# A change to a kernel

A Trainium2 kernel in raw Bass. Each change is traced through the code before it is run; then its result is given, and at the end why.

## The inputs

From the reference program:

~~~python
kernel_name = 'mk_macaron_d2_jaxref_r8_35ed95'
~~~

The reference program's inputs, by name, type and shape:

~~~text
L0_attn_x: float32 [8, 256, 256]
L0_attn_w_qkv: float32 [256, 768]
L0_attn_w_proj: float32 [256, 256]
L0_ffn_w1: float32 [1024, 256]
L0_ffn_b1: float32 [1024]
L0_ffn_w2: float32 [256, 1024]
L0_ffn_b2: float32 [256]
L1_attn_w_qkv: float32 [256, 768]
L1_attn_w_g: float32 [256, 256]
L1_attn_w_proj: float32 [256, 256]
L1_attn_gn_weight: float32 [256]
L1_attn_gn_bias: float32 [256]
L1_ffn_gate_w: float32 [626, 256]
L1_ffn_gate_b: float32 [626]
L1_ffn_vector_pool: float32 [625, 33, 256]
~~~

## The kernel

This version passes the check below. Parts that the changes do not touch are left out, as marked.

~~~python
from contextlib import ExitStack
import concourse.bass as bass
import numpy as np
from concourse import mybir
P = 128
NB, T, D = 8, 256, 256
H, HD = 16, 16
F = 1024
NV, NL, LAYER = 625, 33, 16
KT = D // P
TT = T // P
FT = F // P
NS = NV + 1
NSH = NS // 2
LN_EPS = 1e-5
QUANT_EPS = 1e-8
PAIRS = H // 2
# ... lines 18 to 26 left out
AX = mybir.AxisListType
RMAX = bass.bass_isa.ReduceOp.max
RADD = bass.bass_isa.ReduceOp.add
XN_SCALE = 1024.0
GELU_SCALE = 2.0 ** 14
# ... lines 32 to 62 left out
        e, part, d = row // 64, (row % 64) // HD, row % HD
# ... lines 64 to 75 left out
def macaron_kernel(nc, a, out, schedule=SCHEDULE):
    ctx = ExitStack()
    with ctx:
        def sb(name, shape, dt=F32):
            return ctx.enter_context(nc.sbuf_tensor(name, shape, dt))
        def sem(name):
            return ctx.enter_context(nc.semaphore(name))
        def part(arena, start, shape, dt=F32):
            n = int(np.prod(shape)) * (2 if dt in (F16, BF16) else 4) // 4
            v = arena[:, start // 4:start // 4 + n]
            if dt != F32:
                v = v.bitcast(dt)
            names = "abcde"[:len(shape)]
            return v.rearrange(f"p ({' '.join(names)}) -> p {' '.join(names)}",
                               **{c: s for c, s in zip(names, shape)})
# ... lines 91 to 106 left out
        wg = sb("wg", [P, KT, D])
# ... lines 108 to 110 left out
        gateb = sb("gateb", [P, NS], BF16)
        b1s = sb("b1s", [P, FT])
        b2h = sb("b2h", [P, D])
# ... lines 114 to 119 left out
        vaug = sb("vaug", [P, 2, TT, H, 32])
        kst = sb("kst", [P, NB * PAIRS * 2 * T // 2])
        qst = sb("qst", [P, NB * PAIRS * T // 2])
        late = sb("late", [P, NB * TT * D])
        work = sb("work", [P, 4096])
        kstack = part(kst, 0, [NB, PAIRS, 2, T], F16)
        qstack = part(qst, 0, [NB, PAIRS, T], F16)
        hf = part(qst, 0, [2, FT, T])
        hh = part(qst, 16384, [2, FT, T], F16)
        hl = part(qst, 24576, [2, FT, T], F16)
        w1raw = part(kst, 0, [KT, F])
# ... lines 131 to 139 stand in the diff
        xl = part(late, 10240, [2, KT, T], F16)
        minus = part(late, 12288, [H, P], F16)
        silug = part(late, 0, [NB * TT, D])
        gatew = (part(vouts, 0, [KT, NS]), part(late, 0, [KT, NS]))
        turn1 = part(work, 0, [2, KT, T])
# ... lines 145 to 150 stand in the diff
        mrest = part(table, 4352, [TT, H])
        mparts = sb("mparts", [P, 2, TT, 3, H], BF16)
        mT = sb("mT", [P, 2, T], BF16)
        recip = part(table, 4608, [H])
# ... lines 155 to 157 left out
        scores = part(work, 0, [TT, NS])
        repl = part(work, 8192, [2, TT, D])
# ... lines 160 to 162 left out
        keep = sb("keep", [P, 2, 2, TT])
        saved = sb("saved", [P, 2, TT])
        kept_by = sb("kept_by", [P, TT])
        kept_scale = sb("kept_scale", [P, 2, TT])
        kept_shift = sb("kept_shift", [P, 2, TT])
        def sc(i):
            return small[:, i:i + 1]
        H_SCALE, Y_SCALE, S_SCALE = 0, 1, (2, 3)
        ps = ctx.enter_context(nc.psum_tensor("ps", [P, 8, 512], F32))
        def bank(i, *shape):
            v = ps[:, i, :]
            if not shape:
                return v
            names = "abcd"[:len(shape)]
# ... lines 177 to 188 stand in the diff
        xl_ready, h_done, gelu_done, hh_done, hl_done, y_done, bias_added = (
            sem(n) for n in ("xl_ready", "h_done", "gelu_done", "hh_done", "hl_done", "y_done", "bias_added"))
        projected, multiplied, roped, rh_ready, rl_ready, picked, stacked_act, stacked_dve = (
            sem(n) for n in ("projected", "multiplied", "roped", "rh_ready", "rl_ready", "picked",
                             "stacked_act", "stacked_dve"))
        vg_done, vg_kept = sem("vg_done"), sem("vg_kept")
        s_done, max_done, m_step, m_ready, m_turned, mT_ready, st_done, exp_done = (
            sem(n) for n in ("s_done", "max_done", "m_step", "m_ready", "m_turned", "mT_ready", "st_done", "exp_done"))
        vaug_ready, pv_done, o_kept, o_turned, recip_done, normed = (
            sem(n) for n in ("vaug_ready", "pv_done", "o_kept", "o_turned", "recip_done", "normed"))
        rs_done, masked, copied, centre_step, centred, squared, rooted, scaled, gate_step, gated = (
            sem(n) for n in ("rs_done", "masked", "copied", "centre_step", "centred", "squared",
                             "rooted", "scaled", "gate_step", "gated"))
        out_copied, out_turned, oT_ready, out_done = (sem(n) for n in ("out_copied", "out_turned", "oT_ready", "out_done"))
        sc_done, sc_kept, top_step, index_ready, keep_ready, keep_step, keep_added = (
            sem(n) for n in ("sc_done", "sc_kept", "top_step", "index_ready", "keep_ready", "keep_step", "keep_added"))
        gathered = [sem("gathered0"), sem("gathered1")]
        stored = sem("stored")
        from_one = (o_turned, y_done, keep_added, x_ready, picked, normed, hl_done, hh_done, gated, centred)
        def wait(eng, s, value):
            if not (isinstance(value, int) and value <= 0):
# ... lines 210 to 227 left out
        def following(b):
            return not isinstance(b, int) or b + 1 < NB
        def present(b):
            return not isinstance(b, int) or b < NB
        def preceding(b):
            return not isinstance(b, int) or b >= 1
        def tiles(b):
            return bass.ds(b * TT, TT)
        def tile(b, j):
            return bass.ds(b * TT + j, 1)
# ... lines 238 to 241 left out
            return [(n, NORM_OF[n, i]) for n, i in later if (n, i) in NORM_OF]
        block = ctx.enter_context(nc.Block())
        @block.sync
        def _(sp):
# ... lines 246 to 254 stand in the diff
            sp.dma_start(x[:, TT:, :], x_d[:, TT:, :]).then_inc(in_rest, 16)
            for dst, name in ((picks[:].bitcast(F16), "c_pick"),
                              (minus.rearrange("p a b -> p (a b)"), "c_minus"),
                              (three[:], "c_three")):
                sp.dma_start(dst, a[name]).then_inc(in_const, 16)
            def attention_weights(r):
                if r == 1:
                    wait(sp, x_ready, 2 * NB)
                s = (in_att, in_att1)[r]
                sp.dma_start(wqkv[:], a[f"L{r}_attn_w_qkv"].rearrange("(k p) n -> p k n", p=P)).then_inc(s, 16)
                sp.dma_start(wproj[:], a[f"L{r}_attn_w_proj"].rearrange("(k p) n -> p k n", p=P)).then_inc(s, 16)
# ... lines 266 to 276 stand in the diff
                sp.dma_start(gnw, a["L1_attn_gn_weight"].partition_broadcast(P)).then_inc(in_gn, 16)
                sp.dma_start(gnb, a["L1_attn_gn_bias"].partition_broadcast(P)).then_inc(in_gn, 16)
                sp.dma_start(causal, a["c_causal"]).then_inc(in_gn, 16)
            if ("gate", 1) in schedule:
                wait(sp, gated, NB)
                sp.dma_start(gatew[1], gatew_d).then_inc(in_gatew, 16)
            last = UPDATE_OF[schedule[-1]]
            out_d = out.rearrange("b (j p) d -> p (b j) d", p=P)
            with sp.Fori(0, NB) as b:
                wait(sp, x_ready, b + (last * NB + 1))
                sp.dma_start(out_d[:, tiles(b), :], x[:, tiles(b), :]).then_inc(stored, 16)
            sp.wait_ge(stored, 16 * NB)
        @block.tensor
        def _(pe):
# ... lines 291 to 299 left out
                    turn(l * NB, 0)
            def ffn(r):
                l, u = NORM_OF["ffn", r], UPDATE_OF["ffn", r]
                def up(b, p):
# ... lines 304 to 312 stand in the diff
                            for i, (k, xx) in enumerate((k, xx) for k in range(KT) for xx in (xh, xl)):
                                m = nc.tensor.matmul(bank(1 + q, 2, T)[:, f2, :], w1q[:, k, ft * P:(ft + 1) * P],
                                                     xx[:, p, k, :], start=(i == 0), stop=(i == 2 * KT - 1))
# ... lines 316 to 325 stand in the diff
                                for hx in (hh, hl):
                                    m = nc.tensor.matmul(bank(5 + j)[:, 0:D], hx[:, p, ft, j * P:(j + 1) * P], w2q[:, ft, :],
                                                         start=(ft == 0 and hx is hh), stop=(ft == FT - 1 and hx is hl))
# ... lines 329 to 331 left out
                def step(b, p, h):
                    if present(b):
# ... lines 334 to 338 left out
                    if preceding(b):
                        down(b - 1, 1 - p)
                pipeline(pe, step)
            def project(r):
                l = NORM_OF["project", r]
                pe.wait_ge(att_scaled, r + 1)
# ... lines 345 to 351 stand in the diff
                    for i, (w, c0) in enumerate(((wqkv, 0), (wrot, 0), (wqkv, D), (wrot, D))):
                        wait(pe, multiplied, n * 4 + (i - 3))
                        for c in range(KT):
# ... lines 355 to 378 left out
                def step(b, p, h):
                    if present(b):
# ... lines 381 to 383 left out
                    if preceding(b):
                        stacks(b - 1, 1 - p)
                    if present(b):
                        if r == 0:
                            if isinstance(b, int) and b == 0:
                                wait(pe, x_ready, NB)
                            tokens(wqkv, 2 * D, b, p)
                        else:
                            tokens(wqkv, 2 * D, b * 2 + NB, p)
                            tokens(wg, 0, b * 2 + (NB + 1), p)
# ... lines 394 to 410 left out
            def values(b, p, q, r):
# ... lines 412 to 414 left out
                for j in range(TT):
                    if r == 0:
                        wait(pe, exp_done, b * 8 + (2 * q + j + 1))
                    for g in range(4):
                        h = 4 * q + g
                        cols = slice(0, T) if r == 0 or j == 0 else slice(P, T)
# ... lines 421 to 424 left out
            def attend():
# ... lines 426 to 448 left out
                def scores_T(b, p, q, j, half):
# ... lines 450 to 453 left out
                    for g in (2 * half, 2 * half + 1):
                        pair, e = (4 * q + g) // 2, g % 2
                        dst = bank(2 + 2 * j + g // 2, 2, T)[:, g % 2, :]
# ... lines 457 to 565 left out
            def gate(r):
                l = NORM_OF["gate", r]
                if r == 0:
                    pe.wait_ge(gate_bias_set, 1)
                pe.wait_ge(in_gatew, 16 * (r + 1))
                if r == 1:
                    wait(pe, x_ready, UPDATE_OF["gate", r] * NB)
                def step(b, p, h):
                    if present(b):
                        n = b + r * NB
                        wait(pe, xT_ready, b + (l * NB + 1))
                        for j in range(TT):
                            wait(pe, sc_kept, n * 2 + (j - 1))
                            for half in range(2):
                                dst = bank(1 + 2 * j + half)[:, 0:NSH]
                                cols = slice(half * NSH, (half + 1) * NSH)
                                for k in range(KT):
                                    nc.tensor.matmul(dst, xT[:, p, k, j * P:(j + 1) * P], gatew[r][:, k, cols],
                                                     start=(k == 0), stop=False)
                                m = nc.tensor.matmul(dst, three[:], gateb[:, cols], start=False, stop=True)
# ... lines 586 to 591 left out
            pe.wait_ge(constants_set, 1)
# ... lines 593 to 607 left out
        def _(act):
# ... lines 609 to 618 left out
            def ffn(r):
                l = NORM_OF["ffn", r]
                def gelu(b, p):
# ... lines 622 to 624 left out
                    for q in range(FT // 2):
                        wait(act, h_done, n * 4 + (q + 1))
                        for f2 in range(2):
                            ft = 2 * q + f2
                            m = nc.scalar.activation(hf[:, p, ft, :], bank(1 + q, 2, T)[:, f2, :], ACT.Gelu,
                                                     bias=b1s[:, ft:ft + 1], scale=1.0 / XN_SCALE)
                        m.then_inc(gelu_done, 1)
                def step(b, p, h):
                    if present(b):
                        gelu(b, p)
                    else:
                        keep_next("ffn", r)
                    if following(b):
                        parts(b + (l * NB + 1), 1 - p)
                pipeline(act, step)
# ... lines 640 to 646 stand in the diff
                    wait(act, picked, n * 8 - 8)
                    nc.scalar.activation(rh[:, p], turn1, ACT.Copy).then_inc(rh_ready, 1)
                def stacks(b):
                    n = b + r * NB
                    for s in range(8):
                        which, pair = s // 4, 2 * (s % 4)
                        wait(act, picked, n * 8 + (s + 1))
                        if which == 0:
                            m = nc.scalar.activation(qstack[:, bass.ds(b, 1), pair:pair + 2, :], bank(6 + s % 2, 2, T), ACT.Copy)
                        else:
                            m = nc.scalar.activation(kstack[0:64, bass.ds(b, 1), pair:pair + 2, 0, :],
                                                     bank(6 + s % 2, 2, T)[0:64], ACT.Copy)
                        m.then_inc(stacked_act, 1)
                def keep(dst, func, b, m0):
                    wait(act, vg_done, m0 + 1)
                    nc.scalar.activation(dst[:, tiles(b), :], bank(5, TT, D), func).then_inc(vg_kept, 1)
                def step(b, p, h):
                    if following(b):
                        keep_turned(b + (l * NB + 1), 1 - p)
                    if preceding(b):
                        stacks(b - 1)
                    if present(b):
# ... lines 669 to 675 left out
            def keep_heads(b, p, q, r):
# ... lines 677 to 682 left out
                else:
                    m = nc.scalar.activation(oT[:, p, q, :], bank(6)[:, 0:T], ACT.Copy, scale=sc(S_SCALE[1]))
                m.then_inc(o_kept, 1)
            def attend():
                def keep_max(b, p):
                    wait(act, m_turned, b + 1)
                    nc.scalar.activation(mT[0:3 * H, p, :], bank(7)[0:3 * H, :].bitcast(BF16)[:, 0:T], ACT.Copy).then_inc(mT_ready, 1)
                def exps(b, q, tile_of=range(TT)):
                    for j in tile_of:
                        wait(act, st_done, b * 8 + (2 * q + j + 1))
                        wait(act, pv_done, b * QUADS + (q - 1))
                        nc.scalar.activation(probs[:, q % 2, j], ps[:, 2 + 2 * j:4 + 2 * j, :].rearrange("p a (b n) -> p (a b) n", b=2),
                                             ACT.Exp, scale=sc(S_SCALE[0])).then_inc(exp_done, 1)
                keep_max(0, 0)
                def step(b, p, h):
                    if present(b):
                        exps(b, 0)
                    if preceding(b):
                        keep_heads(b - 1, 1 - p, 3, 0)
                    if present(b):
# ... lines 703 to 710 left out
                    if present(b):
                        exps(b, 3, (1,))
                pipeline(act, step)
            def retain():
# ... lines 715 to 724 left out
                def step(b, p, h):
                    if present(b):
                        past(b, 0)
                    if preceding(b):
                        keep_heads(b - 1, 1 - p, 3, 1)
                    if present(b):
                        past(b, 1)
                        keep_heads(b, p, 0, 1)
                    if preceding(b):
                        square(b - 1, 1 - p, 0)
                    if present(b):
                        past(b, 2)
                        keep_heads(b, p, 1, 1)
                    if preceding(b):
                        square(b - 1, 1 - p, 1)
                    if present(b):
                        past(b, 3)
                        keep_heads(b, p, 2, 1)
                    if preceding(b):
                        root_of_variance(b - 1)
                nc.scalar.activation(sc(29), ident[:, 0:1], ACT.Sqrt)
                pipeline(act, step)
            def output(r):
# ... lines 748 to 751 left out
                def step(b, p, h):
                    if following(b):
                        keep_out(b + 1, 1 - p)
                    elif present(b):
                        keep_next("output", r)
                pipeline(act, step)
            def gate(r):
# ... lines 759 to 766 left out
                def step(b, p, h):
                    if present(b):
                        n = b + r * NB
                        for j in range(TT):
# ... lines 771 to 776 left out
                            if j == 0 and preceding(b):
                                keeping(b - 1, 1 - p)
                    else:
                        keeping(b - 1, 1 - p)
                        keep_next("gate", r)
# ... lines 782 to 792 stand in the diff
                elif name == "project":
                    project(r)
                elif name == "attend":
                    attend()
# ... lines 797 to 803 left out
        def _(dve):
            V = nc.vector
            count = [0]
            def link(ins):
                count[0] += 1
                ins.then_inc(setup_dve, 1)
# ... lines 810 to 841 stand in the diff
                link(V.tensor_tensor(gbhi[:, 2, :], gbrest, gbhi[:, 1, :], ALU.subtract))
                link(V.tensor_scalar(gateb[:], gbhi[:, 0, :], ident[:, 0:1], None, ALU.mult))
                for i in (1, 2):
                    ins = V.scalar_tensor_tensor(out=gateb[:], in0=gbhi[:, i, :], scalar=ident[:, i:i + 1], in1=gateb[:],
                                                 op0=ALU.mult, op1=ALU.add)
                    if i == 1:
                        link(ins)
                ins.then_inc(gate_bias_set, 1)
            def attention_setup(r):
                dve.wait_ge((in_att, in_att1)[r], 16 * 4)
                V.tensor_reduce(sc(22), wqkv[:, :, 0:2 * D], AX.XY, ALU.max, apply_absolute_value=True).then_inc(maxed, 1)
                for k in range(KT):
                    V.tensor_scalar(wrot[:, k, 0:2 * D:2], wqkv[:, k, 1:2 * D:2], -1.0, None, ALU.mult)
                    V.tensor_copy(wrot[:, k, 1:2 * D:2], wqkv[:, k, 0:2 * D:2])
                dve.wait_ge(spread, 4 + r)
                link(V.tensor_scalar(sc(24), sc(23), 1e-30, None, ALU.max))
                power_below(sc(25), sc(24))
                link(V.reciprocal(sc(26), sc(25)))
                link(V.tensor_scalar(sc(27), sc(26), QK_SCALE[r], None, ALU.mult))
                link(V.tensor_scalar(sc(28), sc(25), 1.0 / QK_SCALE[r], None, ALU.mult))
                link(V.scalar_tensor_tensor(out=sc(S_SCALE[r]), in0=sc(28), scalar=HD ** -0.5, in1=sc(28), op0=ALU.mult, op1=ALU.mult))
                t = table[:]
                V.tensor_scalar(t, t, sc(27), None, ALU.mult).then_inc(att_scaled, 1)
            def moments(l, b, p, free=None):
                n = b + l * NB
                if l == 0:
                    if isinstance(b, int) and b == 0:
                        dve.wait_ge(in_first, 16)
                    else:
                        dve.wait_ge(in_rest, 16)
# ... lines 872 to 882 left out
            def normalise(l, b, p):
# ... lines 884 to 886 left out
                for j in range(TT):
                    m = V.tensor_scalar(xn[:, p, j, :], x[:, tile(b, j), :], mv[:, p, j, 0:1], rstd[:, p, j:j + 1],
                                        ALU.subtract, ALU.mult)
# ... lines 890 to 896 left out
            def ffn(r):
                l = NORM_OF["ffn", r]
                def low(b, p):
                    wait(dve, xT_ready, b + (l * NB + 1))
                    V.scalar_tensor_tensor(out=xl[:, p], in0=tr_bank, scalar=XN_SCALE, in1=xh[:, p],
                                           op0=ALU.mult, op1=ALU.subtract).then_inc(xl_ready, 1)
                def gelu_low(b, p):
                    n = b + r * NB
                    wait(dve, y_done, n - 1)
                    for q in range(2):
                        wait(dve, hh_done, n * 2 + (q + 1))
                        fs = slice(FT // 2 * q, FT // 2 * (q + 1))
                        V.scalar_tensor_tensor(out=hl[:, p, fs, :], in0=hf[:, p, fs, :], scalar=sc(H_SCALE), in1=hh[:, p, fs, :],
                                               op0=ALU.mult, op1=ALU.subtract).then_inc(hl_done, 1)
                def add(b):
# ... lines 912 to 914 left out
                    for j in range(TT):
                        xj = x[:, tile(b, j), :]
                        m = V.scalar_tensor_tensor(out=xj, in0=bank(5 + j)[:, 0:D].unsqueeze(1), scalar=sc(Y_SCALE), in1=xj,
# ... lines 918 to 925 stand in the diff
                        low(b + 1, 1 - p)
                    if r == 0 and isinstance(b, int) and b == 0:
                        second_setup()
                    if present(b):
                        gelu_low(b, p)
                    else:
# ... lines 932 to 944 stand in the diff
                    for i, (dst, table) in enumerate(((turn1, 0), (turn2, 1)) * 2):
                        which = i // 2
                        wait(dve, projected, n * 4 + (i + 1))
                        V.tensor_tensor(dst[:, which], bank(1 + i, KT, T), tables[:, table, which], ALU.mult).then_inc(multiplied, 1)
                def low(b, p):
                    n = b + r * NB
                    wait(dve, rh_ready, n + 1)
                    V.tensor_tensor(rl[:, p], turn1, rh[:, p], ALU.subtract).then_inc(rl_ready, 1)
                def stacks(b):
                    n = b + r * NB
                    for s in range(4, 8):
                        pair = 2 * (s % 4)
                        wait(dve, picked, n * 8 + (s + 1))
                        V.tensor_copy(kstack[64:P, bass.ds(b, 1), pair:pair + 2, 1, :], bank(6 + s % 2, 2, T)[64:P]).then_inc(stacked_dve, 1)
                def step(b, p, h):
                    if following(b):
                        norm(l, b + 1, 1 - p)
                    if present(b):
                        multiply(b)
                    if preceding(b):
                        stacks(b - 1)
                    if present(b):
                        low(b, p)
                pipeline(dve, step)
            def attend():
                def maxima(b, p, lo, hi):
                    for s in range(lo, hi):
                        j, pair = s // PAIRS, s % PAIRS
                        wait(dve, s_done, b * 16 + (s + 1))
                        V.tensor_reduce(mx[:, p, j, 2 * pair:2 * pair + 2], bank(s % 2, 2, T), AX.X, ALU.max).then_inc(max_done, 1)
                def max_parts(b, p):
# ... lines 976 to 978 left out
                    V.tensor_tensor(mrest, mx[:, p], mparts[:, p, :, 0, :], ALU.subtract).then_inc(m_step, 1)
# ... lines 980 to 982 left out
                    V.tensor_tensor(mparts[:, p, :, 2, :], mrest, mparts[:, p, :, 1, :], ALU.subtract).then_inc(m_ready, 1)
                def divide(b, tile_of):
                    for j in tile_of:
                        wait(dve, o_turned, b * 2 + (j + 1))
                        heads = bank(7, H, 32)
                        V.reciprocal(recip.unsqueeze(2), heads[:, :, HD:HD + 1]).then_inc(recip_done, 1)
                        wait(dve, recip_done, b * 2 + (j + 1))
                        V.tensor_tensor(vout[:, tile(b, j), :].rearrange("p a (h d) -> p (a h) d", h=H), heads[:, :, 0:HD],
                                        recip.unsqueeze(2).to_broadcast([P, H, HD]), ALU.mult).then_inc(normed, 1)
                maxima(0, 0, 0, 16)
                max_parts(0, 0)
                def step(b, p, h):
                    if following(b):
                        maxima(b + 1, 1 - p, 0, 8)
                    if preceding(b):
# ... lines 998 to 1000 left out
                    if preceding(b):
# ... lines 1002 to 1006 left out
            def retain():
                def mask(b, q):
                    for i, j in ((0, 0), (2, 1)):
# ... lines 1010 to 1012 left out
                        V.tensor_tensor(probs[:, q % 2, j, :, 0:P], bank(3 * (q % 2) + i, 4, P),
                                        causal.unsqueeze(1).to_broadcast([P, 4, P]), ALU.mult).then_inc(masked, 1)
                def centre(b, p, j):
                    wait(dve, o_turned, b * 2 + (2 * NB + j + 1))
                    heads = bank(7, H, 32)[:, :, 0:HD]
                    V.tensor_reduce(gsum[:, j], heads, AX.X, ALU.add).then_inc(centre_step, 1)
                    wait(dve, centre_step, b * 12 + (2 * j + 1))
                    V.tensor_scalar(gneg[:, j], gsum[:, j], -1.0 / HD, None, ALU.mult).then_inc(centre_step, 1)
                    wait(dve, centre_step, b * 12 + (2 * j + 2))
                    V.tensor_tensor(yc[:, p, j], heads, gneg[:, j].unsqueeze(2).to_broadcast([P, H, HD]), ALU.add).then_inc(centred, 1)
                def variance(b):
                    for j in range(TT):
                        wait(dve, squared, b * 2 + (j + 1))
                        V.tensor_reduce(gvar[:, j], ysq[:, j], AX.X, ALU.add).then_inc(centre_step, 1)
                    wait(dve, centre_step, b * 12 + 6)
                    V.tensor_scalar(gve, gvar, 1.0 / HD, LN_EPS, ALU.mult, ALU.add).then_inc(centre_step, 1)
                def scale(b, p):
# ... lines 1030 to 1032 left out
                    V.tensor_tensor(gfix, gve, ginv, ALU.mult).then_inc(centre_step, 1)
                    wait(dve, centre_step, b * 12 + 9)
                    V.tensor_tensor(gfix, gfix, ginv, ALU.mult).then_inc(centre_step, 1)
                    wait(dve, centre_step, b * 12 + 10)
                    V.tensor_scalar(gfix, gfix, -0.5, 1.5, ALU.mult, ALU.add).then_inc(centre_step, 1)
                    wait(dve, centre_step, b * 12 + 11)
                    V.tensor_tensor(grstd, ginv, gfix, ALU.mult).then_inc(centre_step, 1)
# ... lines 1040 to 1042 left out
                    V.tensor_tensor(y, y, grstd.rearrange("p j h -> p (j h)").unsqueeze(2).to_broadcast([P, TT * H, HD]),
                                    ALU.mult).then_inc(scaled, 1)
# ... lines 1045 to 1059 left out
                dve.wait_ge(in_gn, 48)
# ... lines 1061 to 1084 left out
            def gate(r):
# ... lines 1086 to 1098 left out
                def choose(b, p):
# ... lines 1100 to 1102 left out
                    V.tensor_scalar(keep[:, p, 0, :], found[:, p, :, 0], float(NV), 0.5, ALU.is_equal, ALU.mult).then_inc(top_step, 1)
                    wait(dve, top_step, n * 7 + 6)
                    V.tensor_scalar(keep[:, p, 1, :], keep[:, p, 0, :], -1.0, 0.5, ALU.mult, ALU.add)
                    V.tensor_tensor(kept_by[:], saved[:, 1, :], keep[:, p, 0, :], ALU.mult).then_inc(top_step, 1)
                    wait(dve, top_step, n * 7 + 7)
                    V.tensor_scalar(kept_scale[:, p, :], kept_by[:], 1.0, None, ALU.add)
                    V.scalar_tensor_tensor(out=kept_shift[:, p, :], in0=saved[:, 0, :], scalar=-1.0, in1=kept_by[:],
                                           op0=ALU.mult, op1=ALU.mult).then_inc(keep_ready, 1)
                def add(b, p, h):
# ... lines 1112 to 1114 left out
                    for j in range(TT):
                        xj = x[:, tile(b, j), :]
                        m = V.scalar_tensor_tensor(out=xj, in0=repl[:, p, j, :].unsqueeze(1), scalar=keep[:, p, 1, j:j + 1], in1=xj,
                                                   op0=ALU.mult, op1=ALU.add)
                    m.then_inc(x_ready, 1)
                norm(l, 1, 1)
                def step(b, p, h):
                    more = not isinstance(b, int) or b + 2 < NB
                    if present(b):
# ... lines 1124 to 1133 left out
                    if preceding(b):
                        add(b - 1, 1 - p, h - 1 if p == 0 else h)
                pipeline_by_two(dve, step)
            dve.wait_ge(in_ident, 16)
            V.tensor_copy(identb[:], ident[:]).then_inc(constants_set, 1)
# ... lines 1139 to 1153 left out
        def _(pool):
            G = nc.gpsimd
            def root(n, p):
                wait(pool, var_ready, n + 1)
                G.tensor_tensor(rstd[:, p, :], ve[:, p, :], powers[:], ALU.pow).then_inc(rstd_ready, 1)
# ... lines 1159 to 1161 left out
            def ffn(r):
                l = NORM_OF["ffn", r]
                def gelu_high(b, p):
                    n = b + r * NB
                    wait(pool, y_done, n - 1)
                    for q in range(2):
                        wait_apart(pool, gelu_done, n * 4 + (2 * q + 2))
                        fs = slice(FT // 2 * q, FT // 2 * (q + 1))
                        G.tensor_scalar(hh[:, p, fs, :], hf[:, p, fs, :], sc(H_SCALE), 1.0, ALU.mult, ALU.mult).then_inc(hh_done, 1)
                def bias(b):
# ... lines 1172 to 1174 left out
                    G.tensor_tensor(xb, xb, b2h[:].unsqueeze(1).to_broadcast([P, TT, D]), ALU.add).then_inc(bias_added, 1)
                if r == 0:
                    setup()
                def step(b, p, h):
                    if following(b):
# ... lines 1180 to 1206 stand in the diff
            def project(r):
                l = NORM_OF["project", r]
                def step(b, p, h):
                    if following(b):
                        root(b + (l * NB + 1), 1 - p)
                    if present(b):
                        n = b + r * NB
                        wait(pool, multiplied, n * 4 + 4)
                        G.tensor_tensor(turn1, turn1, turn2, ALU.add).then_inc(roped, 1)
                pipeline(pool, step)
            def augment(b, p, r):
# ... lines 1218 to 1220 left out
                G.tensor_copy(vaug[:, p, :, :, 0:HD].rearrange("p j h d -> p (j h) d"),
# ... lines 1222 to 1228 left out
            def retain():
                def gating(b, p):
                    y = yc[:, p].rearrange("p j h d -> p j (h d)")
                    def for_both(w):
                        return w.unsqueeze(1).to_broadcast([P, TT, D])
                    wait(pool, scaled, b + 1)
                    G.tensor_tensor(y, y, for_both(gnw), ALU.mult).then_inc(gate_step, 1)
                    wait(pool, gate_step, b * 2 + 1)
                    G.tensor_tensor(y, y, for_both(gnb), ALU.add).then_inc(gate_step, 1)
                    wait_apart(pool, gate_step, b * 2 + 2)
                    G.tensor_tensor(vout[:, tiles(b), :], y, silug[:, tiles(b), :], ALU.mult).then_inc(gated, 1)
                augment(0, 0, 1)
                pool.wait_ge(in_gn, 48)
                def step(b, p, h):
                    if following(b):
                        augment(b + 1, 1 - p, 1)
                    if preceding(b):
                        gating(b - 1, 1 - p)
                pipeline(pool, step)
            def gate(r):
                l, u = NORM_OF["gate", r], UPDATE_OF["gate", r]
                def gather(b, p):
# ... lines 1251 to 1253 left out
                    for j in range(TT):
                        G.indirect_dma_start(out=repl[:, p, j, :], out_offset=None, in_=a["rows"],
                                             in_offset=bass.IndirectOffsetOnAxis(ap=safe[:, p, j, :], axis=0)).then_inc(gathered[p], 16)
                root(l * NB + 1, 1)
                def step(b, p, h):
                    if not isinstance(b, int) or b + 2 < NB:
                        root(b + (l * NB + 2), p)
                    if present(b):
# ... lines 1262 to 1265 left out
            G.memset(powers[:], -0.5).then_inc(setup_pool, 1)
# ... lines 1267 to 1303 left out
~~~

## The check

Each version is built for the chip and then run in the instruction-level simulator with its race detector on. The run must end, and the outputs must be finite and agree with the reference within bounds. A version can fail by a data race, a semaphore race, a deadlock, NaN or inf, wrong values, a read of memory that it has not written, or a refusal by the build. The simulator fills memory that was never written with NaN and refuses most reads of bytes that still belong to an earlier tile. The race detector takes semaphore waits and drains, with what follows from them, as order. Queue order serves between TensorE's matmuls and transposes, except in the row-tile case below; on another engine it does not order a compute instruction's write after an earlier compute instruction's read, whatever the distance. It also counts as data races, when nothing orders them, two engines on one PSUM bank and 32-partition quadrant, reads included; two matmuls from different row tiles of one tiling mode into one bank and quadrant; and two Pool instructions in which different Q7 cores both read or both write the same 16 partitions, the cores being counted from each operand's start partition. A wait on an engine's compute instruction covers its earlier compute instructions. Most reads of SBUF or PSUM bytes last written under another tensor's name are refused, padding included.

## Change 1, to the kernel above

~~~diff
--- before.py
+++ after.py
@@ -131,9 +131,6 @@
         w2raw = part(kst, 8192, [FT, D])
         over1 = part(kst, 16384, [KT, F])
         over2 = part(kst, 24576, [FT, D])
-        gbraw = part(kst, 32768, [NS])
-        gbrest = part(kst, 36864, [NS])
-        gbhi = part(kst, 40960, [3, NS], BF16)
         w1q = part(late, 0, [KT, F], F16)
         w2q = part(late, 4096, [FT, D], F16)
         xh = part(late, 8192, [2, KT, T], F16)
@@ -145,6 +142,9 @@
         turn2 = part(work, 4096, [2, KT, T])
         rh = part(work, 8192, [2, 2, KT, T], F16)
         rl = part(work, 12288, [2, 2, KT, T], F16)
+        gbraw = part(work, 0, [NS])
+        gbrest = part(work, 4096, [NS])
+        gbhi = part(work, 8192, [3, NS], BF16)
         probs = part(work, 0, [2, TT, 4, T])
         oT = part(turned_x, 0, [2, QUADS, T])
         mx = part(table, 4096, [2, TT, H])
@@ -177,12 +177,13 @@
             return v.rearrange(f"p ({' '.join(names)}) -> p {' '.join(names)}",
                                **{c: s for c, s in zip(names, shape)})
         tr_bank = bank(0, KT, T)
-        in_first, in_rest, in_ident, in_const, in_w1, in_w2, in_small, in_att, in_att1, in_gate, in_gatew, in_gn = (
+        in_first, in_rest, in_ident, in_const, in_w1, in_w2, in_small, in_att, in_att1, in_gate, in_wg, in_gatew, in_gn = (
             sem(n) for n in ("in_first", "in_rest", "in_ident", "in_const", "in_w1", "in_w2", "in_small", "in_att",
-                             "in_att1", "in_gate", "in_gatew", "in_gn"))
+                             "in_att1", "in_gate", "in_wg", "in_gatew", "in_gn"))
         setup_dve, setup_pool, abs_summed, spread = (sem(n) for n in ("setup_dve", "setup_pool", "abs_summed", "spread"))
-        constants_set, w1_quantized, w2_quantized, zeroed, att_scaled, gate_bias_set = (
-            sem(n) for n in ("constants_set", "w1_quantized", "w2_quantized", "zeroed", "att_scaled", "gate_bias_set"))
+        constants_set, w1_quantized, w2_quantized, scales_set, zeroed, att_scaled, gate_bias_set = (
+            sem(n) for n in ("constants_set", "w1_quantized", "w2_quantized", "scales_set", "zeroed", "att_scaled",
+                             "gate_bias_set"))
         maxed = sem("maxed")
         x_ready, norm_step, var_ready, rstd_ready, xn_ready, turned, xT_ready = (
             sem(n) for n in ("x_ready", "norm_step", "var_ready", "rstd_ready", "xn_ready", "turned", "xT_ready"))
@@ -246,9 +247,9 @@
             for s in from_one:
                 sp.sem_inc(s, 1)
             x_d = a["L0_attn_x"].rearrange("b (j p) d -> p (b j) d", p=P)
+            sp.dma_start(w1raw, a["w1T"].rearrange("(k p) n -> p k n", p=P)).then_inc(in_w1, 16)
+            sp.dma_start(x[:, 0:TT, :], x_d[:, 0:TT, :]).then_inc(in_first, 16)
             sp.dma_start(ident[:], a["c_ident"]).then_inc(in_ident, 16)
-            sp.dma_start(x[:, 0:TT, :], x_d[:, 0:TT, :]).then_inc(in_first, 16)
-            sp.dma_start(w1raw, a["w1T"].rearrange("(k p) n -> p k n", p=P)).then_inc(in_w1, 16)
             sp.dma_start(b1s[:], a["b1P"]).then_inc(in_small, 16)
             sp.dma_start(w2raw, a["w2T"].rearrange("(k p) n -> p k n", p=P)).then_inc(in_w2, 16)
             sp.dma_start(b2h[:], a["L0_ffn_b2"].partition_broadcast(P)).then_inc(in_small, 16)
@@ -266,11 +267,11 @@
                 for which in range(2):
                     sp.dma_start(tables[:, which], a["c_tables"][r, which]).then_inc(s, 16)
             attention_weights(0)
-            sp.dma_start(gbraw, a["L1_ffn_gate_b"].partition_broadcast(P)).then_inc(in_gate, 16)
-            sp.dma_start(wg[:], a["L1_attn_w_g"].rearrange("(k p) n -> p k n", p=P)).then_inc(in_gate, 16)
+            sp.dma_start(wg[:], a["L1_attn_w_g"].rearrange("(k p) n -> p k n", p=P)).then_inc(in_wg, 16)
             gatew_d = a["gatewT"].rearrange("(k p) n -> p k n", p=P)
             if ("gate", 0) in schedule:
                 attention_weights(1)
+                sp.dma_start(gbraw, a["L1_ffn_gate_b"].partition_broadcast(P)).then_inc(in_gate, 16)
                 sp.dma_start(gatew[0], gatew_d).then_inc(in_gatew, 16)
             if ("retain", 1) in schedule:
                 wait(sp, picked, 2 * 8 * NB)
@@ -304,9 +305,9 @@
                     n = b + r * NB
                     wait(pe, xT_ready, b + (l * NB + 1))
                     wait(pe, xl_ready, n + 1)
-                    if r == 0 and isinstance(b, int) and b == 0:
-                        pe.wait_ge(w1_quantized, 1)
                     for q in range(FT // 2):
+                        if r == 0 and isinstance(b, int) and b == 0:
+                            pe.wait_ge(w1_quantized, q + 1)
                         wait(pe, gelu_done, n * 4 + (q - 3))
                         for f2 in range(2):
                             ft = 2 * q + f2
@@ -316,10 +317,10 @@
                         m.then_inc(h_done, 1)
                 def down(b, p):
                     n = b + r * NB
-                    if r == 0 and isinstance(b, int) and b == 0:
-                        pe.wait_ge(w2_quantized, 1)
                     wait(pe, x_ready, b + u * NB)
                     for q in range(2):
+                        if r == 0 and isinstance(b, int) and b == 0:
+                            pe.wait_ge(w2_quantized, 2 * (q + 1))
                         wait(pe, hl_done, n * 2 + (q + 1))
                         for j in range(TT):
                             for ft in range(FT // 2 * q, FT // 2 * (q + 1)):
@@ -345,7 +346,7 @@
                 if r == 0:
                     pe.wait_ge(in_const, 16 * 3)
                 if r == 1:
-                    pe.wait_ge(in_gate, 16 * 2)
+                    pe.wait_ge(in_wg, 16)
                 def heads(b, p):
                     n = b + r * NB
                     wait(pe, xT_ready, b + (l * NB + 1))
@@ -640,7 +641,7 @@
             def project(r):
                 l = NORM_OF["project", r]
                 if r == 0:
-                    act.wait_ge(zeroed, 2)
+                    act.wait_ge(zeroed, NB + 1)
                 def high(b, p):
                     n = b + r * NB
                     wait(act, roped, n + 1)
@@ -782,11 +783,13 @@
                 pipeline(act, step)
             act.sem_inc(stacked_act, 2)
             act.sem_inc(stacked_dve, 2)
-            for raw, over, s, i in ((w1raw, over1, in_w1, 8), (w2raw, over2, in_w2, 9)):
-                act.wait_ge(s, 16)
+            def absolute_sum(raw, over, ready, i):
+                act.wait_ge(ready, 16)
                 nc.scalar.activation(over.rearrange("p a b -> p (a b)"), raw.rearrange("p a b -> p (a b)"), ACT.Abs,
                                      accum_out=sc(i)).then_inc(abs_summed, 1)
+            absolute_sum(w1raw, over1, in_w1, 8)
             parts(0, 0)
+            absolute_sum(w2raw, over2, in_w2, 9)
             for name, r in schedule:
                 if name == "ffn":
                     ffn(r)
@@ -810,32 +813,44 @@
                 dve.wait_ge(setup_dve, count[0])
             def power_below(dst, src):
                 link(V.tensor_scalar(dst.bitcast(I32), src.bitcast(I32), EXPONENT_BITS, None, ALU.bitwise_and))
-            def quantize(raw, over, dst, total, done):
-                w = raw.rearrange("p a b -> p (a b)")
-                t = over.rearrange("p a b -> p (a b)")
+            def threshold(total):
                 link(V.tensor_scalar(sc(12), total, 1.0 / (F * D), QUANT_EPS, ALU.mult, ALU.max))
                 link(V.tensor_scalar(sc(13), sc(12), 0.5, None, ALU.mult))
                 link(V.tensor_scalar(sc(14), sc(12), -0.5, None, ALU.mult))
+            def quantize(w, t, dst, done):
                 link(V.tensor_scalar(t, w, sc(13), None, ALU.is_gt))
                 link(V.scalar_tensor_tensor(out=t, in0=w, scalar=sc(14), in1=t, op0=ALU.is_lt, op1=ALU.subtract))
                 link(V.tensor_tensor(t, w, t, ALU.add))
-                V.tensor_tensor(dst.rearrange("p a b -> p (a b)"), w, t, ALU.subtract).then_inc(done, 1)
-            def first_setup():
+                V.tensor_tensor(dst, w, t, ALU.subtract).then_inc(done, 1)
+            def quantize_w1(q):
+                fs = slice(2 * P * q, 2 * P * (q + 1))
+                quantize(w1raw[:, :, fs], over1[:, :, fs], w1q[:, :, fs], w1_quantized)
+            def quantize_w2(q):
+                fs = slice(2 * q, 2 * (q + 1))
+                quantize(w2raw[:, fs, :], over2[:, fs, :], w2q[:, fs, :], w2_quantized)
+            def first_setup(low):
+                dve.wait_ge(spread, 1)
+                threshold(sc(20))
+                quantize_w1(0)
+                low()
+                quantize_w1(1)
                 dve.wait_ge(in_small, 32)
-                link(V.tensor_reduce(sc(10), b1s[:], AX.X, ALU.max, apply_absolute_value=True))
-                V.tensor_scalar(b2h[:], b2h[:], 0.5, None, ALU.mult).then_inc(maxed, 1)
-                dve.wait_ge(spread, 1)
+                V.tensor_scalar(b2h[:], b2h[:], 0.5, None, ALU.mult)
+                V.tensor_reduce(sc(10), b1s[:], AX.X, ALU.max, apply_absolute_value=True).then_inc(maxed, 1)
+                quantize_w1(2)
+                dve.wait_ge(spread, 3)
                 link(V.tensor_scalar(sc(15), sc(16), float(D), None, ALU.add))
                 power_below(sc(17), sc(15))
                 link(V.reciprocal(sc(18), sc(17)))
-                link(V.tensor_scalar(sc(H_SCALE), sc(18), GELU_SCALE, None, ALU.mult))
-                link(V.tensor_scalar(sc(Y_SCALE), sc(17), 0.5 / GELU_SCALE, None, ALU.mult))
-                dve.wait_ge(spread, 2)
-                quantize(w1raw, over1, w1q, sc(20), w1_quantized)
+                V.tensor_scalar(sc(H_SCALE), sc(18), GELU_SCALE, None, ALU.mult)
+                V.tensor_scalar(sc(Y_SCALE), sc(17), 0.5 / GELU_SCALE, None, ALU.mult).then_inc(scales_set, 1)
+                quantize_w1(3)
             def second_setup():
-                dve.wait_ge(spread, 3)
-                quantize(w2raw, over2, w2q, sc(21), w2_quantized)
-                dve.wait_ge(in_gate, 16 * 2)
+                threshold(sc(21))
+                for q in range(FT // 2):
+                    quantize_w2(q)
+            def gate_bias_parts():
+                dve.wait_ge(in_gate, 16)
                 link(V.tensor_copy(gbhi[:, 0, :], gbraw))
                 link(V.tensor_tensor(gbrest, gbraw, gbhi[:, 0, :], ALU.subtract))
                 link(V.tensor_copy(gbhi[:, 1, :], gbrest))
@@ -918,8 +933,9 @@
                                                    op0=ALU.mult, op1=ALU.add)
                     m.then_inc(x_ready, 1)
                 if r == 0:
-                    first_setup()
-                low(0, 0)
+                    first_setup(lambda: low(0, 0))
+                else:
+                    low(0, 0)
                 def step(b, p, h):
                     if following(b):
                         norm(l, b + 1, 1 - p)
@@ -932,13 +948,15 @@
                         norm_next("ffn", r)
                     if isinstance(b, int) and b == NB - 1:
                         attention_setup(r)
+                    if r == 1 and not present(b):
+                        gate_bias_parts()
                     if preceding(b):
                         add(b - 1)
                 pipeline(dve, step)
             def project(r):
                 l = NORM_OF["project", r]
                 if r == 0:
-                    dve.wait_ge(zeroed, 2)
+                    dve.wait_ge(zeroed, NB + 1)
                 def multiply(b):
                     n = b + r * NB
                     wait(dve, rl_ready, n)
@@ -1180,27 +1198,28 @@
                         root(b + (l * NB + 1), 1 - p)
                     if r == 0 and isinstance(b, int) and b == 0:
                         late_setup()
+                        pool.wait_ge(scales_set, 1)
                     if present(b):
                         gelu_high(b, p)
                         bias(b)
+                    if r == 0 and preceding(b):
+                        zero(b - 1)
                     else:
                         root_next("ffn", r)
                     if isinstance(b, int) and b == NB - 1:
                         spread_max(r)
                 pipeline(pool, step)
             def setup():
-                pool.wait_ge(maxed, 1)
-                G.partition_all_reduce(sc(16), sc(10), P, RMAX).then_inc(spread, 1)
                 for i in range(2):
                     pool.wait_ge(abs_summed, i + 1)
                     G.partition_all_reduce(sc(20 + i), sc(8 + i), P, RADD).then_inc(spread, 1)
+                pool.wait_ge(maxed, 1)
+                G.partition_all_reduce(sc(16), sc(10), P, RMAX).then_inc(spread, 1)
             def late_setup():
-                G.memset(vaug[:].rearrange("p a b c d -> p (a b c d)"), 1.0).then_inc(zeroed, 1)
-                G.memset(mT[:].rearrange("p a b -> p (a b)"), 0.0)
-                pool.wait_ge(w1_quantized, 1)
-                pool.wait_ge(w2_quantized, 1)
-                pool.wait_ge(gate_bias_set, 1)
-                G.memset(kst[:], 0.0).then_inc(zeroed, 1)
+                G.memset(vaug[:].rearrange("p a b c d -> p (a b c d)"), 1.0)
+                G.memset(mT[:].rearrange("p a b -> p (a b)"), 0.0).then_inc(zeroed, 1)
+            def zero(b):
+                G.memset(kstack[:, bass.ds(b, 1)], 0.0).then_inc(zeroed, 1)
             def spread_max(r):
                 pool.wait_ge(maxed, 2 + r)
                 G.partition_all_reduce(sc(23), sc(22), P, RMAX).then_inc(spread, 1)
~~~

### Trace

1. Hunks in order.
 - `gbraw`, `gbrest` and `gbhi` move from `kst` to `work` (bytes 0, 4096 and 8192).
 - Semaphores `in_wg` and `scales_set` are added.
 - The first loads are reordered. `wg` signals `in_wg`, and the `gbraw` load moves behind `attention_weights(1)`.
 - PE: `w1_quantized` is waited as `q + 1` and `w2_quantized` as `2 * (q + 1)`. `project(1)` waits `in_wg`.
 - ACT and DVE `project(0)` wait `zeroed, NB + 1`. ACT splits the absolute sums around `parts(0, 0)`.
 - DVE: quantization goes by quarters, `low` is passed into `first_setup`, and `gate_bias_parts` runs in the tail of ffn 1.
 - Pool: `zero(b - 1)` and the `scales_set` wait enter the ffn step, `setup` is reordered, and the `kst` memset is split per batch.

2. Moved gate bias. `gbraw` is 626 fp32 = 2504 bytes, so work 0..2503; `gbrest` is 4096..6599; `gbhi` is 3·626·2 = 3756 bytes, so 8192..11947. Does the load land while attention still uses `work`? It follows `wait(sp, x_ready, 2 * NB)` in `attention_weights(1)` on the same sequencer, so it is issued only after two rounds of x updates. Reads follow `dve.wait_ge(in_gate, 16)`, and one DMA gives 16.

3. First setup, cyclic waits? DVE waits `spread >= 1`. Pool gives that after `abs_summed >= 1`, which is ACT's first sum, dependent only on `in_w1`. DVE then runs `quantize_w1(0)` and `low()`, which needs `xT_ready` 1. The conversion `parts(0, 0)` comes before the second sum on ACT and does not need w2. DVE's `maxed` 1 then lets Pool reach `spread` 3, after sums 1 and 2. The chain has no cycle.

4. Quantization counts. `quantize_w1(q)` for q = 0..3 gives `w1_quantized` 1..4. PE waits 1..4, slice q covers columns 256q..256q+255, and `ft` = 2q, 2q+1 reads exactly those. `w2_quantized` also climbs to 4. PE's q = 0 needs ft 0..3 (count 2) and q = 1 needs ft 4..7 (count 4). Both match.

5. Scalars 12..14 are rewritten by `threshold(sc(21))` after w1's reads. The reads of `sc(13)` and `sc(14)` are inside `link`, which waits. `sc(21)` was produced at `spread` 2 and the wait for 3 precedes it. `H_SCALE` reaches Pool through `scales_set`, whose increment sits on the later `Y_SCALE` instruction; a wait on it covers the earlier one. On DVE the linked instructions of `quantize_w1(3)` give waits after both scale writes. The halved `b2h` is covered by `maxed`, on the following instruction.

6. Per-batch zeroing. One batch of `kstack` is 8·2·256·2 = 8192 bytes, so batch 0 covers `w1raw`, 1 `w2raw`, 2 `over1` and 3 `over2`. `zero(0)` comes in step 1 after `gelu_high(1)`, whose `gelu_done` waits imply that PE passed `w1_quantized` 4. `zero(1)` comes in step 2; `gelu_high(2)` has `wait(pool, y_done, n - 1)`, and batch 0's down had waited `hl_done`, which DVE's `gelu_low(0)` increments after `second_setup()`. The semaphore starts at one (`from_one`), so the value 1 there might be met without a down. However, `gelu_high(2)` also needs h of batch 2, and PE's program order puts `down(0)`'s waits in step 1 before `up(2)` in step 2. That closes it. Intended total: 1 from `mT` plus 8 zeros = 9 = `NB + 1`.

7. The Pool step's branches after the insertion:
 `if present(b): gelu_high(b, p); bias(b)`
 `if r == 0 and preceding(b): zero(b - 1)`
 `else: root_next("ffn", r)`
 The `else` used to belong to `if present(b)`, so `root_next` ran only at b = NB. It now belongs to the inserted `if`. What does each trip do for r = 0?
 - b = 0 (int): `preceding(0)` is 0 >= 1, false, so `root_next("ffn", 0)` runs.
 - b = 4, or a loop register: true, so `zero(b - 1)` only.
 - b = 8: true, so `zero(7)` only; `root_next` is not called where it was before.

8. What does `root_next` do? Its body is left out (1159 to 1161). The printed `root(n, p)` starts with `wait(pool, var_ready, n + 1)`, and the PE counterpart calls `turn(l * NB, 0)`. Pool's `project` step begins with `root(b + (l * NB + 1), 1 - p)`, so it never roots that norm's batch 0. That has to come from `root_next`. With project's norm at l = 1, the call would be `root(8, 0)`, waiting for `var_ready` 9.

9. Can `var_ready` reach 9 while Pool sits in step 0? DVE computes norm 1 in its step 0, with Pool's `root(1, 1)` already issued. In step 1 `norm(l, 2, ...)` needs the root of batch 2, which Pool issues only in its own step 1. DVE's `gelu_low(1)` likewise waits on `hh_done` from Pool's `gelu_high(1)`. The next layer's norm is started by `norm_next` only at b = NB. So `var_ready` stays near 3 and Pool stays blocked; DVE blocks on Pool, and PE and ACT follow.

10. Does the verdict hang on the hidden body? If the call at b = 0 somehow did not block, the missing call at b = 8 would leave project's batch 0 without its `rstd_ready` increment. Its normalisation waits on that root, and Pool's later counts would fall one short. For r = 1 the `else` also runs on every trip, asking for the next norm's root before its x is updated. Each reading ends in a wait that is never met.

11. Remaining places. `in_wg` is 16 for one DMA, and PE waits 16. `gate_bias_parts` increments `gate_bias_set` in the tail of ffn 1, and PE's `gate(0)` waits 1. `pool.wait_ge(gate_bias_set, 1)` and the quantization waits left Pool; step 6 covers the bytes that they guarded.

12. Weighing: buffers, counts and setup order hold on the printed lines. The rebound `else` is certain on every schedule and is met in Pool's first ffn step. The forecast is a hang, with Pool waiting for a variance that DVE cannot produce until Pool moves on.

Verdict before the run: it deadlocks (chance of passing: 3 in 100).

### Result

The version deadlocked.

~~~text
DeadlockException: Deadlock detected!
simulate(): machine quiescent with 7 timeline(s) still parked — deadlock:
  Core 0: DVE waits for PL, PL waits for DVE.
  The program has branches, so an instruction said to be still to come may never run.
  Core 0: DVE is stuck at I-7231 (RegisterAlu, just before kernel.py:903): rstd_ready (Sem128) is 2 and must be >= 3. PL I-9889 (TensorTensor, kernel.py:1176) would add 1, but PL is stuck at it; 29 more instructions would add to it.
  Core 0: PL is stuck at I-9889 (TensorTensor, kernel.py:1176): var_ready (Sem127) is 3 and must be >= 9. DVE I-7226 (TensorScalarPtr, kernel.py:897) adds 1 on each pass of its loop, and DVE is stuck in that loop at I-7231; 25 more instructions would add to it.
  Core 0: SP is stuck at I-78 (DMACopy, kernel.py:265): x_ready (Sem125) is 1 and must be >= 17. DVE I-7267 (TensorScalarPtr, kernel.py:932) would add 1, but comes 12 instructions after I-7231, where DVE is stuck; 31 more instructions would add to it.
  Core 0: ACT is stuck at I-5644 (Activation, kernel.py:616): turned (Sem130) is 2 and must be >= 3. PE I-230 (Matmult, kernel.py:297) would add 1, but comes 4 instructions after I-226, where PE is stuck; 21 more instructions would add to it.
  Core 0: PE is stuck at I-226 (EventSemaphore, just before kernel.py:297): xn_ready (Sem129) is 2 and must be >= 3. DVE I-7234 (TensorScalarPtr, kernel.py:903) would add 1, but comes 2 instructions after I-7231, where DVE is stuck; 25 more instructions would add to it.
~~~

## Trying a fix

Step 7 found this fault. PL at I-9889 wants `var_ready` >= 9 but has 3: batch 0 of norm 1 requested in ffn step 0, as step 8 computed. DVE meanwhile wants `rstd_ready` >= 3. The repair returns `else` to `if present(b)`, keeping `zero(b - 1)` afterwards.

~~~diff
--- before.py
+++ after.py
@@ -1203,8 +1203,8 @@
                         gelu_high(b, p)
                         bias(b)
+                    else:
+                        root_next("ffn", r)
                     if r == 0 and preceding(b):
                         zero(b - 1)
-                    else:
-                        root_next("ffn", r)
                     if isinstance(b, int) and b == NB - 1:
                         spread_max(r)
~~~

`root_next` runs only at b = NB again, where DVE has reached `norm_next`. Each `zero(b - 1)` still follows `gelu_high(b)`, so its ordering holds, and b = 1..8 plus `mT` gives `zeroed` 9. The last zero now follows the root, which does not need it. The remaining risk is a race among the moved gate-bias buffers or memsets that the deadlock hid; the printed waits appear to cover them. Chance of passing: 88 in 100.

The patched version passed the check.

The run confirms that re-pairing the `else:` cures the deadlock (the patched version was not run on a chip). "Each `zero(b - 1)` still follows `gelu_high(b)`" is false at b = 8: `gelu_high` does not run there. Batch 7's 8192 bytes start at 57344, past `over2`. The patch adds no new wait to the source: it moves the `root_next` calls back to b = NB, and there `zero(7)` comes behind `root_next`. The bodies of `root_next` and `norm_next` are left out, so the order in which they meet at b = NB rests on the passing run. The pass does not test each moved buffer alone.

## Why change 1 failed

The deciding rule is Python's if/else pairing, from the code: an `else:` belongs to the `if` directly before it at its indentation. Before the change that was `if present(b):`, which kept `root_next` after the last batch. A chip would be harmed too (not run): the waits are real semaphore waits, and the Trainium skill's page on debugging hangs names unsatisfiable waits as a cause of kernel hangs.

The trace in hindsight. The forecast was right. Steps 7 to 9 decided it. Step 8 rested on the left-out body of `root_next`; the message settles the value that its call waits for.

Step 6 is false in "the value 1 there might be met without a down". SP's `wait(sp, x_ready, 2 * NB)` shows as 17, so the helper likely adds one for a `from_one` semaphore, and `y_done` is awaited at 2.

Step 10 is false in "would leave project's batch 0 without its `rstd_ready` increment" and in "Pool's later counts would fall one short": one call at b = 0 replaces one at b = 8, so a call that completed would leave the r = 0 total unchanged. For that reading, "Each reading ends in a wait that is never met" is therefore not shown.

Step 11 goes too far in "step 6 covers the bytes that they guarded": step 6 names the buffers of batches 0 to 3 only. The `gate_bias_set` wait guarded the gate-bias bytes of `kst` from 32768 on, and those buffers moved to `work`, as step 2 says.

The failing run stops before `zero` executes, so it does not test step 6's byte argument. The patched version keeps `zero` on Pool and passes, which agrees with that argument's conclusion.

To carry over. When a statement block is inserted between an `if` and its `else` in a pipelined step, list which trips now take the `else`, and compare the semaphore value that its call waits for with what the partner engine can have produced by that trip.
